# A change to a kernel

A Trainium2 kernel in raw Bass. Each change is traced through the code before it is run; then its result is given, and at the end why.

## The inputs

From the reference program:

~~~python
kernel_name = 'mk_adj_preln_d1_adj_r2_481446'
_drawn_inputs = setup_inputs
def setup_inputs(seed: int=0):
    np.random.seed(seed)
    _w = jnp.asarray
    def _rec_inputs():
        import jax
        import jax.numpy as jnp
        _gk = jax.random.key(seed)
        x = 7.22e-05 + 1 * jax.random.normal(jax.random.fold_in(_gk, 1), (64, 128, 1024), jnp.float32)
        _a = jax.random.bernoulli(jax.random.fold_in(_gk, 2), 0.125, (128, 128))
        _a = jnp.logical_or(_a, jnp.swapaxes(_a, -1, -2))
        _a = jnp.logical_or(_a, jnp.eye(128, dtype=bool))
        _af = _a.astype(jnp.float32)
        _af = _af * jax.random.uniform(jax.random.fold_in(_gk, 3), (128, 128), jnp.float32, 0.05, 0.27663)
        adj = _af
        return (x, adj)
    x, adj = _rec_inputs()
    def _L0_gnn_setup():
        import jax, jax.numpy as jnp
        import numpy as np
        N, B, T = (1024, 16, 128)
        key = jax.random.key(seed)
        k1, k2, k3, k4 = jax.random.split(key, 4)
        x = jax.random.normal(k1, (B, T, N), dtype=jnp.float32)
        weight = jax.random.normal(k2, (T, T), dtype=jnp.float32) * (1.0 / np.sqrt(T))
        bias = jax.random.normal(k3, (T,), dtype=jnp.float32) * 0.01
        u = jax.random.uniform(k4, (N * N, 2), dtype=jnp.float32, minval=1e-06, maxval=1.0 - 1e-06)
        gumbel = -jnp.log(-jnp.log(u))
        return {'x': x, 'weight': weight, 'bias': bias, 'gumbel': gumbel}
    _L0_gnn_all = _L0_gnn_setup()
    _L0_gnn_in = {k: v for k, v in _L0_gnn_all.items() if k in ('bias', 'gumbel')}
    del _L0_gnn_all
    return {'x': x, 'adj': adj, 'L0_gnn_bias': _L0_gnn_in['bias'], 'L0_gnn_gumbel': _L0_gnn_in['gumbel']}
def setup_inputs(seed=0):
    import zlib
    import numpy as np
    out = dict(_drawn_inputs(seed))
    spreads = {}
    factors = {'L0_gnn_bias': 8.0, 'L0_gnn_gumbel': 3.781}
    for name, (base, spread) in spreads.items():
        noise = np.random.default_rng([zlib.crc32(name.encode()), seed]).standard_normal(out[name].shape)
        drawn = base * np.exp(spread * noise) if base else spread * noise
        out[name] = jnp.asarray(drawn.astype(out[name].dtype))
    for name, factor in factors.items():
        out[name] = (out[name] * factor).astype(out[name].dtype)
    return out
~~~

## The kernel

This version passes the check below. Lines that stand in the diff are not repeated here, as marked.

~~~python
from contextlib import ExitStack
import concourse.bass as bass
from concourse import mybir
ALU = mybir.AluOpType
ACT = mybir.ActivationFunctionType
F32 = mybir.dt.float32
# ... lines 7 to 18 stand in the diff
    S = N // P
    H = N // 2
    G = 4
    RING = 4
    STEPS = B // G // RING
    CHUNKS_STEP = S // STEPS
    XB = 4
    assert T == P and B % (G * RING) == 0 and S % STEPS == 0 and CHUNKS_STEP == 2 and B % XB == 0
    x_btn = x.rearrange("b t n -> t b n")
    out_btn = out.rearrange("b t n -> t b n")
    gumbel_rows = gumbel.rearrange("(c p n) k -> p c n k", p=P, n=N)
    bias_col = bias.rearrange("(t a) -> t a", a=1)
    with ExitStack() as ctx:
        top = [16512]
        def place(offset, name, shape, dtype):
            return nc.alloc_sbuf_tensor_at(name, shape, dtype, offset=offset)
        def region(size):
            start = top[0]
            top[0] += size
            return start
        def keep(name, shape, dtype=F32):
            size = 1
            for s in shape[1:]:
                size *= s
            return place(region(-(-size * (2 if dtype in (BF16, F16) else 4) // 32) * 32), name, shape, dtype)
        def sem(name):
            return ctx.enter_context(nc.semaphore(name))
        ROW = 4 * N
# ... lines 47 to 69 stand in the diff
        col_a = keep("col_a", [P, S])
        col_b = keep("col_b", [P, S])
# ... lines 72 to 77 stand in the diff
        self_common = keep("self_common", [P, S])
        all_common = keep("all_common", [P, S])
        max_common = keep("max_common", [P, 1])
        inv_max = keep("inv_max", [P, 1])
        a = region(RING * G * ROW)
        x1 = place(a, "x1", [P, RING, G, N], F32)
        W_hi = place(a, "W_hi", [P, S, N], F32R)
        W_lo = place(a + S * ROW, "W_lo", [P, S, N], F32R)
        b_ = region(S * ROW)
        noise = place(b_, "noise", [P, S, N], F32)
        y = place(b_, "y", [P, N], F32)
# ... lines 89 to 109 stand in the diff
        ps = ctx.enter_context(nc.psum_tensor("ps", [P, 4, N], F32))
        SUM, COLS, ROWS, Y = 0, 1, 2, 3
        consts_ready = sem("consts_ready")
        consts_zero = sem("consts_zero")
# ... lines 114 to 131 stand in the diff
        sumsq_done = sem("sumsq_done")
        col_v_ready = sem("col_v_ready")
        col_sqrt_ready = sem("col_sqrt_ready")
        col_step = sem("col_step")
        diag_ready = sem("diag_ready")
        row_done = sem("row_done")
        feats_ready = sem("feats_ready")
# ... lines 139 to 154 stand in the diff
        x2_in = [sem(f"x2_in{k}") for k in range(XB)]
        h_ready = sem("h_ready")
        h_hi_ready = sem("h_hi_ready")
        h_lo_ready = sem("h_lo_ready")
        y_done = sem("y_done")
        y_ready = sem("y_ready")
        y_hi_ready = sem("y_hi_ready")
        y_lo_ready = sem("y_lo_ready")
        agg_done = sem("agg_done")
        scaled_ready = sem("scaled_ready")
        result_ready = sem("result_ready")
        result_stored = [sem(f"result_stored{k}") for k in range(2)]
        def rows(t):
            return t.rearrange("p (c n) -> p c n", n=P)
# ... lines 169 to 192 stand in the diff
                sp.wait_ge(result_ready, b + 1)
                sp.dma_start(out_btn[:, ds(b, 1), :], result[:, parity:parity + 1]).then_inc(result_stored[parity], 16)
            with sp.Fori(0, B // XB - 1) as i:
                b = i * XB
                for k in range(XB):
                    store(b + k, k % 2)
                    sp.dma_start(x2[:, k:k + 1], x_btn[:, ds(b + k + XB, 1), :]).then_inc(x2_in[k], 16)
            for k in range(XB):
                store(B - XB + k, k % 2)
            for k in range(2):
                sp.wait_ge(result_stored[k], 16 * (B // 2 + 1))
        @block.gpsimd
        def _(pool):
            pool.memset(ident[:], 0.0).then_inc(consts_zero, 1)
            pool.memset(ones[:], 1.0).then_inc(consts_ready, 1)
            pool.memset(zeros[:], 0.0).then_inc(consts_ready, 1)
            pool.wait_ge(consts_zero, 1)
            pool.affine_select(out=ident[:], in_=ident[:], compare_op=ALU.not_equal, fill=1.0, base=0,
# ... lines 211 to 242 stand in the diff
            with pool.Fori(0, B // XB - 1) as i:
                b = i * XB + 3
                for k in range(XB):
                    low_h(b + k + 1)
                    low_y(b + k, (3 + k) % 2)
# ... lines 248 to 287 stand in the diff
                act.copy(h_hi[:], h[:]).then_inc(h_hi_ready, 1)
            def high_y(b, parity):
                act.wait_ge(y_ready, b + 1)
# ... lines 291 to 304 stand in the diff
                    high_h(b, k, i)
                    high_y(b - 1, (k + 1) % 2)
            high_y(B - 1, (B - 1) % 2)
        @block.vector
        def _(dve):
            def refine(v, root, inv, tmp, out_, sem_, n0):
                dve.reciprocal(inv, root).then_inc(sem_, 1)
                dve.wait_ge(sem_, n0 + 1)
                dve.tensor_tensor(tmp[0], inv, inv, ALU.mult).then_inc(sem_, 1)
                dve.wait_ge(sem_, n0 + 2)
                dve.tensor_tensor(tmp[1], tmp[0], v, ALU.mult).then_inc(sem_, 1)
                dve.wait_ge(sem_, n0 + 3)
                dve.tensor_scalar(tmp[2], tmp[1], -0.5, 1.5, ALU.mult, ALU.add).then_inc(sem_, 1)
# ... lines 318 to 348 stand in the diff
            dve.wait_ge(avg_ready, 1)
            dve.tensor_tensor(feats[:], avg[:], ps[:, ROWS], ALU.mult).then_inc(feats_ready, 1)
            dve.wait_ge(noise_made, S)
            for s in range(S):
# ... lines 353 to 389 stand in the diff
                if not (isinstance(b, int) and b == 0):
                    dve.wait_ge(y_hi_ready, b)
                    dve.wait_ge(y_lo_ready, b)
# ... lines 393 to 399 stand in the diff
                                         in1=x2[:, slot], op0=ALU.add, op1=ALU.add).then_inc(result_ready, 1)
# ... lines 401 to 409 stand in the diff
                    b = i * XB + k
                    scale_y(b)
                    finish(b - 1, (k + 1) % 2, (k - 1) % XB, 16 * (i * 2 + (k - 1) // 2 + 1))
# ... lines 413 to 431 stand in the diff
                mm = pe.matmul(ps[:, COLS, s:s + 1], avg_sq[:, s * P:s * P + P], ones[:, 0:1], start=True, stop=True)
            mm.then_inc(sumsq_done, 1)
            def spread_diag(n):
                pe.wait_ge(diag_ready, n)
                for half in range(2):
                    mm = pe.matmul(ps[:, ROWS, half * H:half * H + H], ones[:],
                                   diag[:, half * (S // 2):(half + 1) * (S // 2), :], start=True, stop=True)
                mm.then_inc(row_done, 1)
            spread_diag(1)
            pe.wait_ge(feats_ready, 1)
            for s in range(S):
                if s >= 2:
                    pe.wait_ge(adj_ready, s - 1)
                for half in range(2):
                    mm = pe.matmul(ps[:, s % 2, half * H:half * H + H], feats[:, s * P:s * P + P],
                                   feats[:, half * H:half * H + H], start=True, stop=True)
                mm.then_inc(sim_done, 1)
# ... lines 449 to 472 stand in the diff
                                       nmask[:, c, half * H:half * H + H], start=(c == 0), stop=(c == S - 1))
                mm.then_inc(common_done, 1)
            def project(b):
                pe.wait_ge(h_hi_ready, b + 1)
                pe.wait_ge(h_lo_ready, b + 1)
                if not (isinstance(b, int) and b == 0):
                    pe.wait_ge(y_ready, b)
                for s in range(S):
                    node = slice(s * P, s * P + P)
                    pe.matmul(ps[:, Y, node], h_hi[:, node], w_hi[:], start=True, stop=False)
# ... lines 483 to 517 stand in the diff
                    project(b + k + 1)
                    aggregate(b + k, (1 + k) % 2)
            aggregate(B - 1, (B - 1) % 2)
_INS = ['x', 'adj', 'L0_gnn_bias', 'L0_gnn_gumbel']
_OUTS = [((64, 128, 1024), 'float32')]
def kernel(**inputs):
    import numpy as _np
    import concourse.bacc as _bacc
    from concourse import mybir as _mybir
    from concourse.bass_utils import run_bass_kernel_spmd as _run
    nc = _bacc.Bacc("TRN2", target_bir_lowering=False, num_devices=1)
    arrays, args = {}, []
    for name in _INS:
        a = _np.ascontiguousarray(inputs[name])
        arrays[f"in_{name}_dram"] = a
        args.append(nc.dram_tensor(f"in_{name}_dram", a.shape, _mybir.dt.from_np(a.dtype), kind="ExternalInput").ap())
    for i, (shape, dtype) in enumerate(_OUTS):
        dt = _mybir.dt.from_np(_np.dtype(dtype))
        args.append(nc.dram_tensor(f"out_{i}_dram", shape, dt, kind="ExternalOutput").ap())
    gnn_program(nc, *args)
    r = _run(nc, [arrays], core_ids=[0])
    got = tuple(r.results[0][f"out_{i}_dram"] for i in range(len(_OUTS)))
    return got[0]
~~~

## The check

Each version is built for the chip and then run in the instruction-level simulator with its race detector on. The run must end, and the outputs must be finite and agree with the reference within bounds. A version can fail by a data race, a semaphore race, a deadlock, NaN or inf, wrong values, a read of memory that it has not written, or a refusal by the build. The simulator fills memory that was never written with NaN and refuses most reads of bytes that still belong to an earlier tile.

## Change 1, to the kernel above

~~~diff
--- before.py
+++ after.py
@@ -7,12 +7,17 @@
 F32R = mybir.dt.float32r
 BF16 = mybir.dt.bfloat16
 F16 = mybir.dt.float16
+I32 = mybir.dt.int32
 AX_X = mybir.AxisListType.X
 RMAX = bass.bass_isa.ReduceOp.max
 ds = bass.ds
 EPS = 1e-5
 NORM_MIN = 1e-12
 DEG_MIN = 1e-6
+H_SCALE = 1024.0
+W_TOP = 2.0 ** 14
+W_MIN = 1e-30
+EXPONENT = 0x7F800000
 def gnn_program(nc, x, weight, bias, gumbel, out):
     B, T, N = x.shape
     P = 128
@@ -47,23 +52,30 @@
         ident = keep("ident", [P, P])
         ident_bf = keep("ident_bf", [P, P], BF16)
         ones = keep("ones", [P, P])
-        ones_r = keep("ones_r", [P, 2], F32R)
         zeros = keep("zeros", [P, H])
         w_in = keep("w_in", [P, P])
-        w_hi = keep("w_hi", [P, P], F32R)
-        w_lo = keep("w_lo", [P, P], F32R)
+        w_cols = keep("w_cols", [P, P])
+        w_hi = keep("w_hi", [P, P], F16)
+        w_lo = keep("w_lo", [P, P], F16)
+        w_max = keep("w_max", [P, 1])
+        w_pow = keep("w_pow", [P, 1])
+        w_pow_inv = keep("w_pow_inv", [P, 1])
+        unscale = keep("unscale", [P, 1])
         bias_sb = keep("bias_sb", [P, 1])
-        halves = keep("halves", [P, G, 2, 6])
-        mean_var = keep("mean_var", [P, G, 2])
+        halves = keep("halves", [P, 2, G, 2, 6])
+        mean_var = keep("mean_var", [P, 2, G, 2])
+        waiting = keep("waiting", [P, 1])
+        c_eps, c_neg, c_half, c_three = (keep(f"c_{n}", [P, G]) for n in ("eps", "neg", "half", "three"))
         var_eps = keep("var_eps", [P, G])
-        waiting = keep("waiting", [P, 1])
+        var_half = keep("var_half", [P, G])
+        neg_mean = keep("neg_mean", [P, G])
         stdev = keep("stdev", [P, G])
         inv0 = keep("inv0", [P, G])
         newton_a = keep("newton_a", [P, G])
         newton_b = keep("newton_b", [P, G])
         newton_c = keep("newton_c", [P, G])
-        rstd = keep("rstd", [P, B])
-        shift = keep("shift", [P, B])
+        affine = keep("affine", [P, 2, 2, G])
+        norms = keep("norms", [P, B // G, 2, G])
         col_v = keep("col_v", [P, S])
         col_sqrt = keep("col_sqrt", [P, S])
         col_inv = keep("col_inv", [P, S])
@@ -72,6 +84,7 @@
         col_c = keep("col_c", [P, S])
         inv_norm = keep("inv_norm", [P, S])
         degree = keep("degree", [P, S])
+        degree_n = keep("degree_n", [P, S])
         has_edge = keep("has_edge", [P, S])
         dinv = keep("dinv", [P, S])
         dinv_out = keep("dinv_out", [P, S])
@@ -89,21 +102,25 @@
         y_hi = place(b_ + ROW, "y_hi", [P, 2, N], F32R)
         y_lo = place(b_ + 3 * ROW, "y_lo", [P, 2, N], F32R)
         scaled = place(b_ + 5 * ROW, "scaled", [P, 2, N], F32)
+        adj_t = place(b_ + 4 * ROW, "adj_t", [P, S, N], BF16)
         c_ = region(4 * ROW)
         pairs = place(c_, "pairs", [P, 2, N, 2], F32)
         square = place(c_, "square", [P, 2, N], F32)
-        edges_common = place(c_ + 2 * ROW, "edges_common", [P, 2, N], F16)
+        weights = place(c_ + 2 * ROW, "weights", [P, 2, N], F32)
         adj = place(region(S * N * 2), "adj", [P, S, N], BF16)
         nmask = place(region(S * N * 2), "nmask", [P, S, N], BF16)
         x2 = place(region(XB * ROW), "x2", [P, XB, N], F32)
-        h = place(region(ROW), "h", [P, N], F32)
-        h_hi = place(region(ROW), "h_hi", [P, N], F32R)
-        h_lo = place(region(ROW), "h_lo", [P, N], F32R)
+        hs = region(ROW)
+        share = place(hs, "share", [P, N], F32)
+        h = place(hs, "h", [P, N], F32)
+        h_hi = place(region(ROW // 2), "h_hi", [P, N], F16)
+        h_lo = place(region(ROW // 2), "h_lo", [P, N], F16)
         g_ = region(4 * ROW)
         avg = place(g_, "avg", [P, N], F32)
         avg_sq = place(g_ + ROW, "avg_sq", [P, N], F32)
         feats = place(g_ + 2 * ROW, "feats", [P, N], F32)
         result = place(g_, "result", [P, 2, N], F32)
+        products = place(g_ + 2 * ROW, "products", [P, N], F32)
         dinv_row = place(g_ + 2 * ROW, "dinv_row", [P, N], F32)
         diag = place(g_ + 3 * ROW, "diag", [P, S, P], F32)
         assert top[0] <= nc.sbuf_usable_end
@@ -114,18 +131,24 @@
         params_in = sem("params_in")
         w_hi_ready = sem("w_hi_ready")
         w_lo_ready = sem("w_lo_ready")
-        ones_r_ready = sem("ones_r_ready")
-        x1_in = [sem(f"x1_in{k}") for k in range(RING)]
+        w_turned = sem("w_turned")
+        w_pow_step = sem("w_pow_step")
+        w_cols_ready = sem("w_cols_ready")
+        share_zero = sem("share_zero")
+        x1_in = [[sem(f"x1_in{k}_{pair}") for pair in range(2)] for k in range(RING)]
         pairs_in = [sem(f"pairs_in{k}") for k in range(2)]
         noise_made = sem("noise_made")
         halves_ready = sem("halves_ready")
         mean_var_ready = sem("mean_var_ready")
         var_eps_ready = sem("var_eps_ready")
         stdev_ready = sem("stdev_ready")
+        inv0_ready = sem("inv0_ready")
         newton_step = sem("newton_step")
-        norm_ready = sem("norm_ready")
+        affine_ready = sem("affine_ready")
+        norms_ready = sem("norms_ready")
         h1_ready = sem("h1_ready")
-        h1_summed = sem("h1_summed")
+        pair_summed = [sem(f"pair_summed{pair}") for pair in range(2)]
+        share_summed = sem("share_summed")
         sum_done = sem("sum_done")
         avg_ready = sem("avg_ready")
         avg_sq_ready = sem("avg_sq_ready")
@@ -139,16 +162,17 @@
         sim_done = sem("sim_done")
         adj_ready = sem("adj_ready")
         sym_done = sem("sym_done")
-        nmask_act = sem("nmask_act")
-        nmask_dve = sem("nmask_dve")
+        adj_t_ready = sem("adj_t_ready")
+        nmask_offdiag = sem("nmask_offdiag")
+        nmask_ready = sem("nmask_ready")
         common_done = sem("common_done")
         self_ready = sem("self_ready")
-        edges_all = sem("edges_all")
-        edges_ready = sem("edges_ready")
+        square_all = sem("square_all")
         square_ready = sem("square_ready")
+        degree_ready = sem("degree_ready")
+        weights_ready = sem("weights_ready")
         W_hi_ready = sem("W_hi_ready")
         W_lo_ready = sem("W_lo_ready")
-        deg_done = sem("deg_done")
         max_ready = sem("max_ready")
         dinv_ready = sem("dinv_ready")
         dinv_row_ready = sem("dinv_row_ready")
@@ -169,24 +193,26 @@
         block = ctx.enter_context(nc.Block())
         @block.sync
         def _(sp):
-            def load_group(j, k):
-                sp.dma_start(x1[:, k], x_btn[:, ds((j * RING + k) * G, G), :]).then_inc(x1_in[k], 16)
-            def load_pairs(j, k):
-                sp.dma_start(pairs[:, k], gumbel_rows[:, j * 2 + k]).then_inc(pairs_in[k], 16)
+            def load_pair(start, k, pair):
+                sp.dma_start(x1[:, k, 2 * pair:2 * pair + 2], x_btn[:, ds(start, 2), :]).then_inc(x1_in[k][pair], 16)
             for k in range(RING):
-                load_group(0, k)
+                for pair in range(2):
+                    load_pair(k * G + 2 * pair, k, pair)
                 if k == 0:
                     sp.dma_start(w_in[:], weight).then_inc(params_in, 16)
                     sp.dma_start(bias_sb[:], bias_col).then_inc(params_in, 16)
-                if k % 2:
-                    load_pairs(0, k // 2)
             with sp.Fori(1, STEPS) as j:
                 for k in range(RING):
-                    sp.wait_ge(h1_summed, (j - 1) * RING + k + 1)
-                    load_group(j, k)
-                    if k % 2:
-                        sp.wait_ge(noise_made, (j - 1) * 2 + k // 2 + 1)
-                        load_pairs(j, k // 2)
+                    g = (j - 1) * RING + k
+                    for pair in range(2):
+                        sp.wait_ge(pair_summed[pair], g + 1)
+                        if pair == 0:
+                            sp.wait_ge(share_summed, g + 1)
+                        load_pair((g + RING) * G + 2 * pair, k, pair)
+            for c in range(S):
+                if c >= 2:
+                    sp.wait_ge(noise_made, c - 1)
+                sp.dma_start(pairs[:, c % 2], gumbel_rows[:, c]).then_inc(pairs_in[c % 2], 16)
             for k in range(XB):
                 sp.dma_start(x2[:, k], x_btn[:, k]).then_inc(x2_in[k], 16)
             def store(b, parity):
@@ -211,32 +237,56 @@
                                pattern=[[-1, P]], channel_multiplier=1).then_inc(consts_ready, 1)
             pool.wait_ge(consts_ready, 3)
             pool.tensor_copy(ident_bf[:], ident[:]).then_inc(consts_ready, 1)
-            pool.wait_ge(params_in, 32)
-            pool.wait_ge(w_hi_ready, 1)
-            pool.tensor_tensor(w_lo[:], w_in[:], w_hi[:].bitcast(F32), ALU.subtract).then_inc(w_lo_ready, 1)
+            for tile, value in ((c_eps, EPS), (c_neg, -1.0), (c_half, H_SCALE / 2), (c_three, 1.5 * H_SCALE)):
+                pool.memset(tile[:], value).then_inc(consts_ready, 1)
+            pool.memset(share[:], 0.0).then_inc(share_zero, 1)
+            pool.wait_ge(consts_ready, 8)
+            pool.wait_ge(share_zero, 1)
             with pool.Fori(0, STEPS) as j:
-                for k in range(2):
-                    pool.wait_ge(pairs_in[k], 16 * (j + 1))
-                    pool.tensor_tensor(noise[:, ds(j * 2 + k, 1), :], pairs[:, k:k + 1, :, 1], pairs[:, k:k + 1, :, 0],
-                                       ALU.subtract).then_inc(noise_made, 1)
+                for k in range(RING):
+                    g = j * RING + k
+                    mean, var = (mean_var[:, k % 2, :, n] for n in range(2))
+                    scale, shift = (affine[:, k % 2, n] for n in range(2))
+                    pool.wait_ge(mean_var_ready, (g + 1) * G)
+                    pool.tensor_tensor(var_eps[:], var, c_eps[:], ALU.add).then_inc(var_eps_ready, 1)
+                    pool.tensor_tensor(neg_mean[:], mean, c_neg[:], ALU.mult).then_inc(newton_step, 1)
+                    pool.wait_ge(var_eps_ready, g + 1)
+                    pool.tensor_tensor(var_half[:], var_eps[:], c_half[:], ALU.mult).then_inc(newton_step, 1)
+                    pool.wait_ge(inv0_ready, g + 1)
+                    pool.tensor_tensor(newton_a[:], inv0[:], inv0[:], ALU.mult).then_inc(newton_step, 1)
+                    pool.wait_ge(newton_step, 6 * g + 3)
+                    pool.tensor_tensor(newton_b[:], newton_a[:], var_half[:], ALU.mult).then_inc(newton_step, 1)
+                    pool.wait_ge(newton_step, 6 * g + 4)
+                    pool.tensor_tensor(newton_c[:], c_three[:], newton_b[:], ALU.subtract).then_inc(newton_step, 1)
+                    pool.wait_ge(newton_step, 6 * g + 5)
+                    pool.tensor_tensor(scale, newton_c[:], inv0[:], ALU.mult).then_inc(newton_step, 1)
+                    pool.wait_ge(newton_step, 6 * g + 6)
+                    pool.tensor_tensor(shift, neg_mean[:], scale, ALU.mult).then_inc(affine_ready, 1)
+                    pool.wait_ge(h1_ready, g * G + 1)
+                    pool.tensor_tensor(share[:], share[:], x1[:, k, 0], ALU.add).then_inc(share_summed, 1)
+            for c in range(S):
+                pool.wait_ge(pairs_in[c % 2], 16 * (c // 2 + 1))
+                pool.tensor_tensor(noise[:, c], pairs[:, c % 2, :, 1], pairs[:, c % 2, :, 0],
+                                   ALU.subtract).then_inc(noise_made, 1)
             def low_h(b):
                 pool.wait_ge(h_hi_ready, b + 1)
                 if not (isinstance(b, int) and b == 0):
                     pool.wait_ge(y_done, b)
-                pool.tensor_tensor(h_lo[:], h[:], h_hi[:].bitcast(F32), ALU.subtract).then_inc(h_lo_ready, 1)
+                pool.tensor_tensor(h_lo[:], h[:], h_hi[:], ALU.subtract).then_inc(h_lo_ready, 1)
             def low_y(b, parity):
                 pool.wait_ge(y_hi_ready, b + 1)
                 if not (isinstance(b, int) and b < 2):
                     pool.wait_ge(agg_done, b - 1)
                 pool.tensor_tensor(y_lo[:, parity], y[:], y_hi[:, parity].bitcast(F32),
                                    ALU.subtract).then_inc(y_lo_ready, 1)
-            for s in range(S):
+            low_h(0)
+            for s in range(S):
+                if s == S - 1:
+                    pool.wait_ge(self_ready, S)
+                    pool.partition_all_reduce(all_common[:], self_common[:], P, RMAX).then_inc(max_ready, 1)
                 pool.wait_ge(W_hi_ready, s + 1)
-                pool.tensor_tensor(W_lo[:, s], square[:, s % 2], W_hi[:, s].bitcast(F32),
+                pool.tensor_tensor(W_lo[:, s], weights[:, s % 2], W_hi[:, s].bitcast(F32),
                                    ALU.subtract).then_inc(W_lo_ready, 1)
-            pool.wait_ge(self_ready, S)
-            pool.partition_all_reduce(all_common[:], self_common[:], P, RMAX).then_inc(max_ready, 1)
-            low_h(0)
             for b in range(3):
                 low_h(b + 1)
                 low_y(b, b % 2)
@@ -248,40 +298,38 @@
             low_y(B - 1, (B - 1) % 2)
         @block.scalar
         def _(act):
-            act.wait_ge(params_in, 32)
-            act.copy(w_hi[:], w_in[:]).then_inc(w_hi_ready, 1)
-            act.wait_ge(consts_ready, 1)
-            act.copy(ones_r[:], ones[:, 0:2]).then_inc(ones_r_ready, 1)
-            with act.Fori(0, STEPS) as j:
+            act.wait_ge(w_turned, 2)
+            act.copy(w_hi[:], ps[:, Y, 0:P]).then_inc(w_hi_ready, 1)
+            def stdev_of(g):
+                act.wait_ge(var_eps_ready, g + 1)
+                act.activation(stdev[:], var_eps[:], ACT.Sqrt).then_inc(stdev_ready, 1)
+            def h1(g, k, q):
+                act.activation(x1[:, k, q], x1[:, k, q], ACT.Relu, scale=affine[:, k % 2, 0, q:q + 1],
+                               bias=affine[:, k % 2, 1, q:q + 1]).then_inc(h1_ready, 1)
+            def h1_group(j, k, last=False):
+                g = j * RING + k
+                act.wait_ge(affine_ready, g + 1)
+                for q in range(G):
+                    if q == G - 1 and not last:
+                        stdev_of(g + 1)
+                    h1(g, k, q)
+            stdev_of(0)
+            with act.Fori(0, STEPS - 1) as j:
                 for k in range(RING):
-                    g = j * RING + k
-                    act.wait_ge(var_eps_ready, g + 1)
-                    act.activation(stdev[:], var_eps[:], ACT.Sqrt).then_inc(stdev_ready, 1)
-                    act.wait_ge(norm_ready, g + 1)
-                    for q in range(G):
-                        act.activation(x1[:, k, q], x1[:, k, q], ACT.Relu, scale=rstd[:, ds(g * G + q, 1)],
-                                       bias=shift[:, ds(g * G + q, 1)]).then_inc(h1_ready, 1)
+                    h1_group(j, k)
+            for k in range(RING):
+                h1_group(STEPS - 1, k, last=(k == RING - 1))
             act.wait_ge(sum_done, 1)
-            act.activation(avg_sq[:], ps[:, SUM], ACT.Square, scale=1.0 / B).then_inc(avg_sq_ready, 1)
-            act.activation(avg[:], ps[:, SUM], ACT.Copy, scale=1.0 / B).then_inc(avg_ready, 1)
+            act.activation(avg_sq[:], ps[:, SUM], ACT.Square, scale=1.0 / (B * H_SCALE)).then_inc(avg_sq_ready, 1)
+            act.activation(avg[:], ps[:, SUM], ACT.Copy, scale=1.0 / (B * H_SCALE)).then_inc(avg_ready, 1)
             act.wait_ge(col_v_ready, 1)
             act.activation(col_sqrt[:], col_v[:], ACT.Sqrt).then_inc(col_sqrt_ready, 1)
-            for s in range(S):
-                act.wait_ge(sym_done, s + 1)
-                act.activation(nmask[:, s, 0:H], ps[:, 2 + s % 2, 0:H], ACT.Sign).then_inc(nmask_act, 1)
-            for s in range(S):
-                act.wait_ge(edges_ready, s + 1)
-                if s >= 2:
-                    act.wait_ge(W_lo_ready, s - 1)
-                act.activation(square[:, s % 2], edges_common[:, s % 2], ACT.Square).then_inc(square_ready, 1)
-                act.wait_ge(square_ready, s + 1)
-                act.copy(W_hi[:, s], square[:, s % 2]).then_inc(W_hi_ready, 1)
             def high_h(b, slot, turn):
                 act.wait_ge(x2_in[slot], 16 * (turn + 1))
                 if not (isinstance(b, int) and b == 0):
                     act.wait_ge(h_lo_ready, b)
-                act.activation(h[:], x2[:, slot], ACT.Relu, scale=rstd[:, ds(b, 1)],
-                               bias=shift[:, ds(b, 1)]).then_inc(h_ready, 1)
+                scale, shift = (norms[:, ds(turn, 1), n, slot:slot + 1] for n in range(2))
+                act.activation(h[:], x2[:, slot], ACT.Relu, scale=scale, bias=shift).then_inc(h_ready, 1)
                 act.wait_ge(h_ready, b + 1)
                 if not (isinstance(b, int) and b == 0):
                     act.wait_ge(y_done, b)
@@ -291,14 +339,32 @@
                 if not (isinstance(b, int) and b < 2):
                     act.wait_ge(agg_done, b - 1)
                 act.copy(y_hi[:, parity], y[:]).then_inc(y_hi_ready, 1)
+            act.wait_ge(norms_ready, B // G)
             high_h(0, 0, 0)
+            for s in range(S):
+                act.wait_ge(sym_done, s + 1)
+                act.copy(adj_t[:, s], ps[:, 2 + s % 2]).then_inc(adj_t_ready, 1)
+            for s in range(S):
+                act.wait_ge(self_ready, s + 1)
+                if s >= 2:
+                    act.wait_ge(weights_ready, s - 1)
+                    act.wait_ge(degree_ready, s - 1)
+                act.activation(square[:, s % 2], ps[:, s % 2], ACT.Square).then_inc(square_all, 1)
+                if s:
+                    act.wait_ge(weights_ready, s)
+                    act.copy(W_hi[:, s - 1], weights[:, (s - 1) % 2]).then_inc(W_hi_ready, 1)
             act.wait_ge(col_v_ready, 2)
             act.activation(col_sqrt[:], col_v[:], ACT.Sqrt).then_inc(col_sqrt_ready, 1)
-            act.wait_ge(row_done, 2)
-            act.copy(dinv_row[:], ps[:, ROWS]).then_inc(dinv_row_ready, 1)
-            for b in range(3):
-                high_h(b + 1, b + 1, 0)
-                high_y(b, b % 2)
+            act.wait_ge(weights_ready, S)
+            act.copy(W_hi[:, S - 1], weights[:, (S - 1) % 2]).then_inc(W_hi_ready, 1)
+            high_y(0, 0)
+            for b in range(1, 4):
+                high_h(b, b, 0)
+                if b > 1:
+                    high_y(b - 1, (b - 1) % 2)
+                if b == 1:
+                    act.wait_ge(row_done, 2)
+                    act.copy(dinv_row[:], ps[:, ROWS]).then_inc(dinv_row_ready, 1)
             with act.Fori(1, B // XB) as i:
                 for k in range(XB):
                     b = i * XB + k
@@ -318,31 +384,59 @@
                 dve.wait_ge(sem_, n0 + 4)
                 dve.tensor_tensor(out_, tmp[2], inv, ALU.mult).then_inc(sem_, 1)
                 dve.wait_ge(sem_, n0 + 5)
-            with dve.Fori(0, STEPS) as j:
+            dve.wait_ge(w_turned, 1)
+            dve.tensor_reduce(w_max[:], ps[:, Y, 0:P], AX_X, ALU.max, apply_absolute_value=True).then_inc(w_pow_step, 1)
+            dve.wait_ge(w_pow_step, 1)
+            dve.tensor_scalar(w_pow[:], w_max[:], W_MIN, None, ALU.max).then_inc(w_pow_step, 1)
+            dve.wait_ge(w_pow_step, 2)
+            dve.tensor_scalar(w_pow_inv[:].bitcast(I32), w_pow[:].bitcast(I32), EXPONENT, None,
+                              ALU.bitwise_and).then_inc(w_pow_step, 1)
+            dve.wait_ge(w_pow_step, 3)
+            dve.tensor_scalar(unscale[:], w_pow_inv[:], 1.0 / (W_TOP * H_SCALE), None, ALU.mult).then_inc(w_pow_step, 1)
+            dve.reciprocal(w_pow[:], w_pow_inv[:]).then_inc(w_pow_step, 1)
+            dve.wait_ge(w_pow_step, 5)
+            dve.tensor_scalar(w_cols[:], ps[:, Y, 0:P], w_pow[:, 0:1], W_TOP, ALU.mult, ALU.mult).then_inc(w_cols_ready, 1)
+            dve.wait_ge(w_hi_ready, 1)
+            dve.tensor_tensor(w_lo[:], ps[:, Y, 0:P], w_hi[:], ALU.subtract).then_inc(w_lo_ready, 1)
+            def invert(g):
+                dve.wait_ge(stdev_ready, g + 1)
+                dve.reciprocal(inv0[:], stdev[:]).then_inc(inv0_ready, 1)
+            def note(g, parity):
+                dve.wait_ge(affine_ready, g + 1)
+                dve.tensor_scalar(norms[:, ds(g, 1)], affine[:, parity:parity + 1], 1.0, None,
+                                  ALU.mult).then_inc(norms_ready, 1)
+            def statistics(j, k, first=False):
+                g = j * RING + k
+                for q in range(G):
+                    if q % 2 == 0:
+                        dve.wait_ge(x1_in[k][q // 2], 16 * (j + 1))
+                    dve.bn_stats(halves[:, k % 2, q, 0], x1[:, k, q, 0:H]).then_inc(halves_ready, 1)
+                    if q:
+                        dve.wait_ge(halves_ready, (g * G + q) * 2)
+                    dve.bn_stats(halves[:, k % 2, q, 1], x1[:, k, q, H:N]).then_inc(halves_ready, 1)
+                    if q:
+                        dve.bn_aggr(mean_var[:, k % 2, q - 1], halves[:, k % 2, q - 1]).then_inc(mean_var_ready, 1)
+                    if q == 0 and not first:
+                        invert(g - 1)
+                    if q == G - 1 and not first:
+                        note(g - 1, (k - 1) % 2)
+                dve.wait_ge(halves_ready, (g + 1) * G * 2)
+                dve.memset(waiting[:], 0.0)
+                dve.bn_aggr(mean_var[:, k % 2, G - 1], halves[:, k % 2, G - 1]).then_inc(mean_var_ready, 1)
+            for k in range(RING):
+                statistics(0, k, first=(k == 0))
+            with dve.Fori(1, STEPS) as j:
                 for k in range(RING):
-                    g = j * RING + k
-                    dve.wait_ge(x1_in[k], 16 * (j + 1))
-                    for q in range(G):
-                        for half in range(2):
-                            dve.bn_stats(halves[:, q, half], x1[:, k, q, half * H:half * H + H]).then_inc(halves_ready, 1)
-                    dve.wait_ge(halves_ready, (g + 1) * 2 * G)
-                    dve.memset(waiting[:], 0.0)
-                    for q in range(G):
-                        dve.bn_aggr(mean_var[:, q], halves[:, q]).then_inc(mean_var_ready, 1)
-                    dve.wait_ge(mean_var_ready, (g + 1) * G)
-                    dve.tensor_scalar(var_eps[:], mean_var[:, :, 1], EPS, None, ALU.add).then_inc(var_eps_ready, 1)
-                    dve.wait_ge(stdev_ready, g + 1)
-                    refine(var_eps[:], stdev[:], inv0[:], (newton_a[:], newton_b[:], newton_c[:]),
-                           rstd[:, ds(g * G, G)], newton_step, g * 5)
-                    dve.scalar_tensor_tensor(out=shift[:, ds(g * G, G)], in0=mean_var[:, :, 0], scalar=-1.0,
-                                             in1=rstd[:, ds(g * G, G)], op0=ALU.mult, op1=ALU.mult).then_inc(norm_ready, 1)
+                    statistics(j, k)
+            invert(B // G - 1)
+            note(B // G - 1, 1)
             dve.wait_ge(sumsq_done, 1)
             dve.tensor_scalar(col_v[:], ps[:, COLS, 0:S], NORM_MIN ** 2, None, ALU.max).then_inc(col_v_ready, 1)
             dve.wait_ge(col_sqrt_ready, 1)
             cols = (col_a[:], col_b[:], col_c[:])
             refine(col_v[:], col_sqrt[:], col_inv[:], cols, inv_norm[:], col_step, 0)
             ident_rows = ident[:].unsqueeze(1).to_broadcast([P, S, P])
-            dve.wait_ge(consts_ready, 4)
+            dve.wait_ge(consts_ready, 8)
             dve.tensor_tensor(diag[:], ident_rows, inv_norm[:].unsqueeze(2).to_broadcast([P, S, P]),
                               ALU.mult).then_inc(diag_ready, 1)
             dve.wait_ge(row_done, 1)
@@ -353,37 +447,39 @@
                 dve.wait_ge(sim_done, s + 1)
                 dve.tensor_tensor(adj[:, s], ps[:, s % 2], noise[:, s], ALU.is_gt).then_inc(adj_ready, 1)
             for s in range(S):
-                dve.wait_ge(sym_done, s + 1)
-                dve.tensor_scalar(nmask[:, s, H:N], ps[:, 2 + s % 2, H:N], 1.0, None, ALU.min).then_inc(nmask_dve, 1)
+                node = slice(s * P, s * P + P)
+                dve.wait_ge(adj_t_ready, s + 1)
+                dve.tensor_tensor(nmask[:, s], adj[:, s], adj_t[:, s], ALU.max).then_inc(nmask_offdiag, 1)
+                dve.wait_ge(nmask_offdiag, s + 1)
+                dve.tensor_tensor(nmask[:, s, node], nmask[:, s, node], ident_bf[:], ALU.max).then_inc(nmask_ready, 1)
             for s in range(S):
                 node = slice(s * P, s * P + P)
                 dve.wait_ge(common_done, s + 1)
+                dve.tensor_reduce(self_common[:, s:s + 1], ps[:, s % 2, node], AX_X, ALU.max).then_inc(self_ready, 1)
+                dve.wait_ge(square_all, s + 1)
+                dve.scalar_tensor_tensor(out=square[:, s % 2, node], in0=square[:, s % 2, node], scalar=1.0,
+                                         in1=square[:, s % 2, node], op0=ALU.is_gt,
+                                         op1=ALU.mult).then_inc(square_ready, 1)
+                dve.wait_ge(square_ready, s + 1)
+                dve.tensor_tensor_reduce(products[:], square[:, s % 2], adj_t[:, s], 1.0, 0.0, ALU.mult, ALU.add,
+                                         degree[:, s:s + 1]).then_inc(degree_ready, 1)
                 if s >= 2:
-                    dve.wait_ge(square_ready, s - 1)
-                dve.tensor_tensor(edges_common[:, s % 2], ps[:, s % 2], adj[:, s], ALU.mult).then_inc(edges_all, 1)
-                dve.tensor_reduce(self_common[:, s:s + 1], ps[:, s % 2, node], AX_X, ALU.max).then_inc(self_ready, 1)
-                dve.wait_ge(edges_all, s + 1)
-                dve.scalar_tensor_tensor(out=edges_common[:, s % 2, node], in0=ps[:, s % 2, node], scalar=1.0,
-                                         in1=edges_common[:, s % 2, node], op0=ALU.is_gt,
-                                         op1=ALU.mult).then_inc(edges_ready, 1)
+                    dve.wait_ge(W_lo_ready, s - 1)
+                dve.tensor_tensor(weights[:, s % 2], square[:, s % 2], adj[:, s], ALU.mult).then_inc(weights_ready, 1)
             dve.wait_ge(max_ready, 1)
             dve.tensor_reduce(max_common[:], all_common[:], AX_X, ALU.max).then_inc(col_step, 1)
             dve.wait_ge(col_step, 6)
             dve.reciprocal(inv_max[:], max_common[:]).then_inc(col_step, 1)
             dve.wait_ge(col_step, 7)
-            dve.wait_ge(deg_done, 1)
-            dve.tensor_scalar(degree[:], ps[:, COLS, 0:2 * S:2], inv_max[:, 0:1], None, ALU.mult).then_inc(col_step, 1)
+            dve.wait_ge(degree_ready, S)
+            dve.tensor_scalar(degree_n[:], degree[:], inv_max[:, 0:1], None, ALU.mult).then_inc(col_step, 1)
             dve.wait_ge(col_step, 8)
-            dve.tensor_scalar(col_v[:], degree[:], DEG_MIN, None, ALU.max).then_inc(col_v_ready, 1)
-            dve.tensor_scalar(has_edge[:], degree[:], 0.0, None, ALU.is_gt).then_inc(col_step, 1)
+            dve.tensor_scalar(col_v[:], degree_n[:], DEG_MIN, None, ALU.max).then_inc(col_v_ready, 1)
+            dve.tensor_scalar(has_edge[:], degree_n[:], 0.0, None, ALU.is_gt).then_inc(col_step, 1)
             dve.wait_ge(col_sqrt_ready, 2)
             refine(col_v[:], col_sqrt[:], col_inv[:], cols, inv_norm[:], col_step, 9)
             dve.tensor_tensor(dinv[:], inv_norm[:], has_edge[:], ALU.mult).then_inc(dinv_ready, 1)
             dve.wait_ge(dinv_ready, 1)
-            dve.tensor_scalar(dinv_out[:], dinv[:], inv_max[:, 0:1], None, ALU.mult).then_inc(dinv_ready, 1)
-            dve.wait_ge(dinv_ready, 2)
-            dve.tensor_tensor(diag[:], ident_rows, dinv_out[:].unsqueeze(2).to_broadcast([P, S, P]),
-                              ALU.mult).then_inc(diag_ready, 1)
             dinv_rows = dinv[:].unsqueeze(2).to_broadcast([P, S, P])
             def scale_y(b):
                 dve.wait_ge(y_done, b + 1)
@@ -393,7 +489,8 @@
                 dve.tensor_tensor(rows(y[:]), rows(ps[:, Y]), dinv_rows, ALU.mult).then_inc(y_ready, 1)
             def finish(b, parity, slot, stored):
                 dve.wait_ge(agg_done, b + 1)
-                dve.tensor_tensor(scaled[:, parity], ps[:, parity], dinv_row[:], ALU.mult).then_inc(scaled_ready, 1)
+                dve.scalar_tensor_tensor(out=scaled[:, parity], in0=ps[:, parity], scalar=unscale[:, 0:1],
+                                         in1=dinv_row[:], op0=ALU.mult, op1=ALU.mult).then_inc(scaled_ready, 1)
                 dve.wait_ge(scaled_ready, b + 1)
                 dve.wait_ge(result_stored[parity], stored)
                 dve.scalar_tensor_tensor(out=result[:, parity], in0=scaled[:, parity], scalar=bias_sb[:, 0:1],
@@ -401,9 +498,15 @@
             dve.nop().then_inc(result_stored[0], 16)
             dve.nop().then_inc(result_stored[1], 16)
             scale_y(0)
+            dve.tensor_scalar(dinv_out[:], dinv[:], inv_max[:, 0:1], None, ALU.mult).then_inc(dinv_ready, 1)
+            dve.wait_ge(dinv_ready, 2)
+            dve.tensor_tensor(diag[:], ident_rows, dinv_out[:].unsqueeze(2).to_broadcast([P, S, P]),
+                              ALU.mult).then_inc(diag_ready, 1)
+            scale_y(1)
             dve.wait_ge(dinv_row_ready, 1)
             for b in range(3):
-                scale_y(b + 1)
+                if b:
+                    scale_y(b + 1)
                 finish(b, b % 2, b, 16 * (b // 2 + 1))
             with dve.Fori(1, B // XB) as i:
                 for k in range(XB):
@@ -413,19 +516,29 @@
             finish(B - 1, (B - 1) % 2, XB - 1, 16 * ((B - 1) // 2 + 1))
         @block.tensor
         def _(pe):
+            def turn(src):
+                pe.transpose(ps[:, Y, 0:P], src, ident[:]).then_inc(w_turned, 1)
             pe.wait_ge(consts_ready, 4)
             for half in range(2):
                 pe.matmul(ps[:, SUM, half * H:half * H + H], ident[:], zeros[:], start=True, stop=False)
+            pe.wait_ge(params_in, 32)
+            turn(w_in[:])
+            pe.wait_ge(w_cols_ready, 1)
+            turn(w_cols[:])
             with pe.Fori(0, STEPS) as j:
                 for k in range(RING):
-                    for q in range(G):
-                        pe.wait_ge(h1_ready, (j * RING + k) * G + q + 1)
+                    g = j * RING + k
+                    for q in range(1, G):
+                        pe.wait_ge(h1_ready, g * G + q + 1)
                         for half in range(2):
                             mm = pe.matmul(ps[:, SUM, half * H:half * H + H], ident[:],
                                            x1[:, k, q, half * H:half * H + H], start=False, stop=False)
-                    mm.then_inc(h1_summed, 1)
+                        if q % 2:
+                            mm.then_inc(pair_summed[q // 2], 1)
+            pe.wait_ge(share_summed, B // G)
             for half in range(2):
-                mm = pe.matmul(ps[:, SUM, half * H:half * H + H], ident[:], zeros[:], start=False, stop=True)
+                mm = pe.matmul(ps[:, SUM, half * H:half * H + H], ident[:], share[:, half * H:half * H + H],
+                               start=False, stop=True)
             mm.then_inc(sum_done, 1)
             pe.wait_ge(avg_sq_ready, 1)
             for s in range(S):
@@ -449,24 +562,15 @@
             pe.wait_ge(adj_ready, S)
             for s in range(S):
                 if s >= 2:
-                    pe.wait_ge(nmask_act, s - 1)
-                    pe.wait_ge(nmask_dve, s - 1)
-                for half in range(2):
-                    bank = ps[:, 2 + s % 2, half * H:half * H + H]
-                    mine = range(half * (S // 2), (half + 1) * (S // 2))
-                    for d in mine:
-                        block_d = bank[:, (d - mine[0]) * P:(d - mine[0] + 1) * P]
-                        pe.matmul(block_d, adj[:, d, s * P:s * P + P], ident_bf[:], start=(d == mine[0]), stop=False)
-                        if d == s:
-                            pe.matmul(block_d, ident_bf[:], ident_bf[:], start=False, stop=False)
-                    mm = pe.matmul(bank, ident_bf[:], adj[:, s, half * H:half * H + H], start=False, stop=True)
+                    pe.wait_ge(adj_t_ready, s - 1)
+                for d in range(S):
+                    mm = pe.matmul(ps[:, 2 + s % 2, d * P:d * P + P], adj[:, d, s * P:s * P + P], ident_bf[:],
+                                   start=True, stop=True)
                 mm.then_inc(sym_done, 1)
-            pe.wait_ge(nmask_act, S)
-            pe.wait_ge(nmask_dve, S)
+            pe.wait_ge(nmask_ready, S)
             for s in range(S):
                 if s >= 2:
-                    pe.wait_ge(edges_ready, s - 1)
-                    pe.wait_ge(self_ready, s - 1)
+                    pe.wait_ge(square_all, s - 1)
                 for c in range(S):
                     for half in range(2):
                         mm = pe.matmul(ps[:, s % 2, half * H:half * H + H], nmask[:, c, s * P:s * P + P],
@@ -483,35 +587,30 @@
                     pe.matmul(ps[:, Y, node], h_hi[:, node], w_lo[:], start=False, stop=False)
                     mm = pe.matmul(ps[:, Y, node], h_lo[:, node], w_hi[:], start=False, stop=True)
                 mm.then_inc(y_done, 1)
-            def aggregate(b, parity):
+            def aggregate(b, parity, first=False):
                 pe.wait_ge(y_hi_ready, b + 1)
-                pe.wait_ge(y_lo_ready, b + 1)
                 if not (isinstance(b, int) and b < 2):
                     pe.wait_ge(scaled_ready, b - 1)
                 for s in range(S):
-                    node = slice(s * P, s * P + P)
-                    for y_part, W_part in ((y_hi, W_hi), (y_hi, W_lo), (y_lo, W_hi)):
+                    if first:
+                        pe.wait_ge(W_lo_ready, s + 1)
+                    for W_part in (W_hi, W_lo):
                         for half in range(2):
-                            mm = pe.matmul(ps[:, parity, half * H:half * H + H], y_part[:, parity, node],
-                                           W_part[:, s, half * H:half * H + H],
-                                           start=(s == 0 and y_part is y_hi and W_part is W_hi),
-                                           stop=(s == S - 1 and y_part is y_lo))
+                            pe.matmul(ps[:, parity, half * H:half * H + H], y_hi[:, parity, s * P:s * P + P],
+                                      W_part[:, s, half * H:half * H + H],
+                                      start=(s == 0 and W_part is W_hi), stop=False)
+                pe.wait_ge(y_lo_ready, b + 1)
+                for s in range(S):
+                    for half in range(2):
+                        mm = pe.matmul(ps[:, parity, half * H:half * H + H], y_lo[:, parity, s * P:s * P + P],
+                                       W_hi[:, s, half * H:half * H + H], start=False, stop=(s == S - 1))
                 mm.then_inc(agg_done, 1)
             pe.wait_ge(w_lo_ready, 1)
             project(0)
-            pe.wait_ge(W_hi_ready, S)
-            pe.wait_ge(W_lo_ready, S)
-            pe.wait_ge(ones_r_ready, 1)
-            for s in range(S):
-                for c in range(S):
-                    for part in (W_hi, W_lo):
-                        mm = pe.matmul(ps[:, COLS, 2 * s:2 * s + 2], part[:, c, s * P:s * P + P], ones_r[:],
-                                       start=(c == 0 and part is W_hi), stop=(c == S - 1 and part is W_lo))
-            mm.then_inc(deg_done, 1)
+            project(1)
+            pe.wait_ge(square_all, S)
+            aggregate(0, 0, first=True)
             spread_diag(2)
-            project(1)
-            pe.wait_ge(edges_ready, S)
-            aggregate(0, 0)
             with pe.Fori(0, (B - 2) // 2) as i:
                 b = i * 2 + 1
                 for k in range(2):
~~~

### Trace

**1. Hunks, in order.**
- Constants: I32, H_SCALE, W_TOP, W_MIN, EXPONENT.
- Small tiles: `w_hi`/`w_lo` to F16, new `w_cols`, `w_max`, `w_pow`, `w_pow_inv`, `unscale`, `c_*`, `affine`, `norms`, two-slot `halves`/`mean_var`, `degree_n`.
- Regions: `adj_t` in `b_`, `weights` in `c_`, `share` over `h`, `products` over `feats`, halved `h_hi`/`h_lo`.
- Semaphores renamed or added.
- sync: x1 loaded in pairs, gumbel loads moved after the x1 loop.
- gpsimd: Newton steps, `share` sum, noise after the loop, all-reduce inside the W_lo loop.
- scalar: `stdev_of` one group ahead, `adj_t`, `square`, W_hi delayed by one.
- vector: weight scaling, pipelined statistics, `adj_t`-based `nmask` and degree, `unscale`.
- tensor: two transposes in `Y`, sum over q=1..3 plus `share`, plain sym transposes, `project(1)` before `aggregate(0)`.

**2. Weight scaling.** PE waits `consts_ready` 4 and `params_in` 32 (both DMAs), then transposes into `ps[:, Y, 0:P]`. DVE waits `w_turned` 1; `w_pow_step` goes 1 (max), 2 (floor), 3 (mask), 4 and 5 (unscale, reciprocal), with waits at 1, 2, 3 and 5. `w_cols` is read by PE only after `w_cols_ready`, which also ends DVE's bank read. ACT reads at `w_turned` 2 and DVE after `w_hi_ready`, so bank 6 never has two users. Partition is the output feature, so `unscale` matches the partition of `ps[:, parity]` in `finish`. Scaled size is below 2·2^14 = 32768, inside F16. The mask is legal as raw bits: the Trainium skill's DVE scalar operand page says bit-vector immediates are raw 32-bit patterns. Whether the builder accepts this integer immediate is not shown; nothing printed speaks against it.

**3. consts_ready.** Pool increments: ones 1, zeros 2, select 3, ident_bf 4, then 8 after four memsets. Can a wait for 4 be met without ident_bf? All increments come from one engine, and the copy precedes the memsets there. `noise_made` uses intermediate values of a one-engine counter in the same manner. DVE's wait was raised to 8. Closed.

**4. Newton on gpsimd.** Per group `newton_step` gains six: neg_mean, var_half, a, b, c, scale. The waits 6g+3, +4, +5, +6 cover each operand; at g=0 they are 3, 4, 5, 6, and at g=15 they are 93 to 96. Value: (1.5·1024 − inv0²·var·512)·inv0 = 1024/σ refined. The sum is divided by B·H_SCALE. `var_eps` is rewritten at g+1 only after `inv0_ready` g+1, hence after ACT's sqrt. `inv0` is rewritten after `stdev_ready` g+2, which follows `var_eps` of g+1, issued after the waited scale of g.

**5. Two-slot buffers.** Does pool's `affine` write at g+2 hit ACT's reads of g? Pool needs `inv0_ready` g+3, from `stdev_of(g+2)`, issued by ACT inside group g+1 after h1(g,3). ACT is strict FIFO. DVE's `note(g)` lies in `statistics(g+1)`, before the `mean_var_ready` that pool awaits. `mean_var` slot g%2 is rewritten in group g+2 at q=1, after `invert(g+1)`, so after pool used g. Parity for k=0 is (−1)%2 = 1, right for an odd g−1. `bn_aggr` at q follows `halves_ready` 8g+2q, which covers q−1.

**6. Lookahead cycle?** ACT at q=3 of group 0 waits `var_eps_ready` 2. Pool needs `h1_ready` 1 (already issued, q=0), then `mean_var_ready` 8. DVE `statistics(0,1)` needs `stdev_ready` 1 and `affine_ready` 1, both done. The chain moves. For group 4 the loads need `pair_summed` 1 and `share_summed` 1 from group 0, which PE and pool give; pair 1 needs only h1(0,3), issued before group 3. The last group omits the lookahead: sqrt runs 0..15 exactly.

**7. `share`.** Each add reads the preceding add's result without waiting on `share_summed`. Between adds, pool waits on `var_eps_ready` and `newton_step` increments from instructions it issued after the earlier add. Also each core reads only partitions it wrote itself, while the skill's GPSIMD page confines its warning to partitions of a different core. First use waits `share_zero`. PE waits `share_summed` 16 before reading; ACT writes `h` on those bytes after `sum_done`. Closed, though it leans on pool completing in order.

**8. x1 reuse.** Pair 0 holds q=0 (pool) and q=1 (PE, `pair_summed[0]`); both are waited. Pair 1 ends with q=3. For j=3, k=3, g=11: start is 15·4, frames 60..63. In range.

**9. Overlays.** `adj_t` lies at rows 4..7 of `b_`, under noise, `y_lo[1]` and `scaled`. ACT writes it after `sym_done`, which follows `adj_ready` 8, so noise is spent. Its last reader is DVE's degree at s=7, before `scale_y`, before either later tenant is written. `products` replaces `feats` after all `sim_done`; `dinv_row` follows `row_done` 2. `weights` and `square` follow DVE's wait for `noise_made` 8. `avg` is dead when `result` is written. One row is saved overall, so space shrinks.

**10. Masks, degrees.** Sym writes adj^T blocks, each complete with start and stop, so clearing bits harms nothing. `nmask` = max(adj, adj_t), then the identity in block s, with a wait between. The old degree was a column sum of square·adj; the square is symmetric, so row sums against `adj_t` agree. (square>1)·square matches the old ps>1 test. ACT reads the bank after `self_ready`, DVE having finished; PE reuses it after `square_all` s−1.

**11. Common loop, s=7.** DVE's weights wait needs `W_lo_ready` 6; pool's s=5 needs `W_hi_ready` 6, given by ACT in its s=6 pass. Pool finishes s=6, then waits `self_ready` 8 and reduces without needing `W_hi_ready` 8. So `max_ready` precedes ACT's `col_v_ready` 2, then the last W_hi. No cycle. `col_step`: 5, 6, 7, 8, 9, then refine waits from 10.

**12. Start of the pipeline.** DVE `scale_y(0)` needs `y_done` 1 from `project(0)`. ACT runs high_y(0), then high_h(1), then waits `row_done` 2. PE runs project(1), then aggregate(0), which needs `y_lo_ready` 1: pool low_h(1) uses `h_hi_ready` 2, issued before that ACT wait. `spread_diag(2)` needs `diag_ready` 2, issued before `scale_y(1)`. The wait ends. Aggregate(0) reuses banks 0 and 1 after `square_all` 8, covering both readers. Later trips keep their counts: project(2) needs `y_ready` 2, aggregate(2) needs `scaled_ready` 1; both are supplied.

**13. Operand forms.** In `high_h`, `norms[:, ds(turn, 1), n, slot:slot+1]` has one element per partition but two unit free dims. The Trainium skill speaks of a `[128,1]` pointer operand and does not say how a `[128,1,1]` view is checked; the element count is right. With XB = G, turn i and slot k index frame 4i+k. F16 pairs with F16 in each projection matmul; dropped h_lo·w_lo is near 2^-22 relative.

**14. Weighing.** No race, cycle or value fault was found. The riskiest new access is the two-slot `affine` rewrite, closed by `stdev_of(g + 1)` placed before `h1(g, k, 3)`. Residual doubt is a builder objection to the unit-dim scale view or the integer mask, or the detector's view of `share`. The forecast is a pass.

Verdict before the run: it passes the check (chance of passing: 80 in 100).

### Result

The version passed the check.

## Why change 1 passed

A near version failed with a data race:

~~~text
PsumBankConflict: PSUM bank conflict (core 0): Activation READ(ps) and the earlier DVE READ(ps) both use PSUM bank 0, partitions 0-31, and nothing orders them: the earlier instruction is DVE instruction #280 and engine Activation is only synchronized with DVE instructions through #279.
Prior Instruction I-1281 : DVE TensorReduce wait:S[common_done]>=1 out=[dt.float32@self_common_91_set:[[8, 128], [1, 1]]] in=[dt.float32@ps_set:[[4096, 128], [1, 128]]] op=AluOpType.max axis=AxisListType.X  update:S[self_ready]++1
[cut]
~~~

From that version to this one (the hunks that bear on the fault; 3 others are left out):

~~~diff
--- before.py
+++ after.py
@@ -347,5 +346,5 @@
                 act.copy(adj_t[:, s], ps[:, 2 + s % 2]).then_inc(adj_t_ready, 1)
             for s in range(S):
-                act.wait_ge(common_done, s + 1)
+                act.wait_ge(self_ready, s + 1)
                 if s >= 2:
                     act.wait_ge(weights_ready, s - 1)
@@ -459,5 +458,5 @@
                 dve.tensor_reduce(self_common[:, s:s + 1], ps[:, s % 2, node], AX_X, ALU.max).then_inc(self_ready, 1)
                 dve.wait_ge(square_all, s + 1)
-                dve.scalar_tensor_tensor(out=square[:, s % 2, node], in0=ps[:, s % 2, node], scalar=1.0,
+                dve.scalar_tensor_tensor(out=square[:, s % 2, node], in0=square[:, s % 2, node], scalar=1.0,
                                          in1=square[:, s % 2, node], op0=ALU.is_gt,
                                          op1=ALU.mult).then_inc(square_ready, 1)
@@ -572,5 +571,5 @@
             for s in range(S):
                 if s >= 2:
-                    pe.wait_ge(square_ready, s - 1)
+                    pe.wait_ge(square_all, s - 1)
                 for c in range(S):
                     for half in range(2):
@@ -610,5 +609,5 @@
             project(0)
             project(1)
-            pe.wait_ge(square_ready, S)
+            pe.wait_ge(square_all, S)
             aggregate(0, 0, first=True)
             spread_diag(2)
~~~

The place that could most easily break is the squares loop. At s = 0, `tensor_reduce(self_common[:, s:s + 1], ps[:, s % 2, node], ...)` on DVE and `activation(square[:, s % 2], ps[:, s % 2], ACT.Square)` on ACT both read PSUM bank 0.

The Trainium skill's PSUM page counts reads against reads as a collision when two engines meet in one bank and quadrant.

In the near version both readers waited only for `common_done`. The message names exactly this pair: the DVE TensorReduce, and an Activation engine synchronized only through #279 while the reduce is #280.

Here ACT has `act.wait_ge(self_ready, s + 1)`. The reduce itself raises `self_ready`, so its read has completed before ACT reads.

DVE then tests `in0=square[:, s % 2, node]`, so it has no PSUM read after ACT's. `square_all` therefore follows the last reader of the tile, and PE's `pe.wait_ge(square_all, s - 1)` and `pe.wait_ge(square_all, S)` are enough before the banks are rewritten. Those waits alone, with the old `in0=ps[...]`, would have left PE unordered against DVE's second read (not run).

The test is unchanged in value: for these nonnegative counts, square > 1 holds exactly where the count is > 1.

On a chip. No chip run of this version is shown, and a pass in the simulator leaves that open.

The trace in hindsight. The forecast was right. Step 10 decided the point that the near version broke: "ACT reads the bank after `self_ready`, DVE having finished; PE reuses it after `square_all` s−1". Step 12 closed the same banks for `aggregate(0)`. Step 14 ranked the `affine` rewrite as riskiest, while the recorded near failure lay in step 10's loop. The pass settles for build and simulator the doubts over the `[128,1,1]` scale view, the integer mask and the detector's view of `share`. The `share` argument also rested on gpsimd increments arriving in order. No verdict depended on a left-out line.

To carry over. When one engine's PSUM read is moved to another engine, check that every other reader of that bank and quadrant is ordered against it, reads against reads included. Before the next matmul waits on a single reader's semaphore, check that this reader comes after all the others.
